# A change to a kernel

A Trainium2 kernel in raw Bass. Each change is traced through the code before it is run; then its result is given, and at the end why.

## The inputs

From the reference program:

~~~python
kernel_name = 'mk_adj_resnorm_d2_adj_r2_12f4eb'
_drawn_inputs = setup_inputs
def setup_inputs(seed: int=0):
    np.random.seed(seed)
    _w = jnp.asarray
    def _rec_inputs():
        import jax
        import jax.numpy as jnp
        _gk = jax.random.key(seed)
        x = -0.0002928 + 1 * jax.random.normal(jax.random.fold_in(_gk, 1), (16, 512, 256), jnp.float32)
        _w = (1.0 + jnp.arange(512, dtype=jnp.float32)) ** (-0.5)
        _w = _w / _w.mean()
        _pij = jnp.clip(0.0078125 * _w[:, None] * _w[None, :], 0.0, 1.0)
        _a = jax.random.uniform(jax.random.fold_in(_gk, 2), (16, 512, 512)) < _pij
        _a = jnp.logical_or(_a, jnp.eye(512, dtype=bool))
        _af = _a.astype(jnp.float32)
        _af = _af * jax.random.uniform(jax.random.fold_in(_gk, 3), (16, 512, 512), jnp.float32, 0.05, 1)
        adj = _af
        return (x, adj)
    x, adj = _rec_inputs()
    def _L0_gnn_setup():
        import jax, jax.numpy as jnp
        import numpy as np
        N = 4096
        F = 256
        C = 256
        key = jax.random.key(seed)
        k1, k2, k3 = jax.random.split(key, 3)
        X = jax.random.normal(k1, (1, N, F), dtype=jnp.float32)
        A = jax.random.uniform(k2, (1, N, N), dtype=jnp.float32)
        kernel = jax.random.normal(k3, (F, C), dtype=jnp.float32) * (1.0 / np.sqrt(F))
        bias = jnp.zeros((C,), dtype=jnp.float32)
        return {'X': X, 'A': A, 'kernel': kernel, 'bias': bias}
    _L0_gnn_all = _L0_gnn_setup()
    _L0_gnn_in = {k: v for k, v in _L0_gnn_all.items() if k in ('kernel', 'bias')}
    del _L0_gnn_all
    def _L1_gnn_setup():
        import jax, jax.numpy as jnp
        import numpy as np
        B, N, DIN, DOUT, K = (4, 1024, 256, 256, 3)
        key = jax.random.key(seed)
        ks = jax.random.split(key, 8)
        X = jax.random.normal(ks[0], (B, N, DIN), dtype=jnp.float32)
        A = jax.random.uniform(ks[1], (B, N, N), dtype=jnp.float32)
        Wv = jax.random.normal(ks[2], (DIN, DOUT), dtype=jnp.float32) * 0.02
        bv = jax.random.normal(ks[3], (DOUT,), dtype=jnp.float32) * 0.02
        aw = jax.random.normal(ks[4], (2 * DOUT, 1), dtype=jnp.float32) * 0.05
        ab = jax.random.normal(ks[5], (1,), dtype=jnp.float32) * 0.05
        Wk = jax.random.normal(ks[6], (K, DIN, DOUT), dtype=jnp.float32) * 0.02
        bk = jax.random.normal(ks[7], (K, DOUT), dtype=jnp.float32) * 0.02
        return {'X': X, 'A': A, 'Wv': Wv, 'bv': bv, 'aw': aw, 'ab': ab, 'Wk': Wk, 'bk': bk}
    _L1_gnn_all = _L1_gnn_setup()
    _L1_gnn_in = {k: v for k, v in _L1_gnn_all.items() if k in ('Wv', 'bv', 'aw', 'ab', 'Wk', 'bk')}
    del _L1_gnn_all
    return {'x': x, 'adj': adj, 'L0_gnn_kernel': _L0_gnn_in['kernel'], 'L0_gnn_bias': _L0_gnn_in['bias'], 'L1_gnn_Wv': _L1_gnn_in['Wv'], 'L1_gnn_bv': _L1_gnn_in['bv'], 'L1_gnn_aw': _L1_gnn_in['aw'], 'L1_gnn_ab': _L1_gnn_in['ab'], 'L1_gnn_Wk': _L1_gnn_in['Wk'], 'L1_gnn_bk': _L1_gnn_in['bk']}
def setup_inputs(seed=0):
    import zlib
    import numpy as np
    out = dict(_drawn_inputs(seed))
    spreads = {'L0_gnn_bias': (0.0, 0.1)}
    factors = {'L1_gnn_Wv': 2.96, 'L1_gnn_bv': 8.0, 'L1_gnn_aw': 3.019}
    for name, (base, spread) in spreads.items():
        noise = np.random.default_rng([zlib.crc32(name.encode()), seed]).standard_normal(out[name].shape)
        drawn = base * np.exp(spread * noise) if base else spread * noise
        out[name] = jnp.asarray(drawn.astype(out[name].dtype))
    for name, factor in factors.items():
        out[name] = (out[name] * factor).astype(out[name].dtype)
    return out
~~~

## The kernel

This version passes the check below. Parts that the changes do not touch are left out, as marked.

~~~python
from contextlib import ExitStack
import concourse.bass as bass
from concourse import mybir
F32 = mybir.dt.float32
F32R = mybir.dt.float32r
ALU = mybir.AluOpType
ACT = mybir.ActivationFunctionType
AX_X = mybir.AxisListType.X
P = 128
SLOPE = 0.2
NORM_EPS = 1e-5
SUM_EPS = 1e-12
def graph_layers(nc, x, adj, adj_t, kern, bias, wv, bv, aw, ab, wk, bk, out):
    G, N, F = x.shape
    NB = N // P
    FB = F // P
    FS = NB // FB
    NE = F + 2
    S_J, S_I = F, F + 1
    assert NB == 4 and FB == 2 and G % 2 == 0
    x_rows = x.rearrange("g (b p) f -> (g b) p f", p=P)
    adj_rows = adj.rearrange("g (b p) m -> (g b) p m", p=P)
    adj_t_rows = adj_t.rearrange("g (b p) m -> (g b) p m", p=P)
    out_rows = out.rearrange("g (b p) f -> (g b) p f", p=P)
    def graph_of(rows, t):
        return rows[bass.ds(t, NB), :, :].rearrange("b p f -> p b f")
    with ExitStack() as ctx:
        def sb(name, shape, dt=F32):
            return ctx.enter_context(nc.sbuf_tensor(name, shape, dt))
        def sem(name):
            return ctx.enter_context(nc.semaphore(name))
        agg_ps = [ctx.enter_context(nc.psum_tensor(f"agg_ps{f}", [P, N], F32)) for f in range(FB)]
        ring = [ctx.enter_context(nc.psum_tensor(f"ring{i}", [P, 512], F32)) for i in range(NB)]
# ... lines 34 to 40 stand in the diff
        score_bias = sb("score_bias", [P, 1])
        ident = sb("ident", [P, P])
        ones4 = sb("ones4", [P, NB])
        minus_half = sb("minus_half", [P, NB])
        a_t = [sb(f"a_t{k}", [P, NB, N]) for k in range(2)]
        a_nat = sb("a_nat", [P, NB, N])
        xin = [sb(f"xin{k}", [P, NB, F]) for k in range(2)]
        ah_hi, ah_lo = sb("ah_hi", [P, NB, N], F32R), sb("ah_lo", [P, NB, N], F32R)
        diag = sb("diag", [P, NB, P])
        deg = sb("deg", [P, NB])
        deg1 = sb("deg1", [P, NB])
        dh = [sb(f"dh{k}", [P, NB]) for k in range(2)]
        xd_hi, xd_lo = sb("xd_hi", [P, NB, F], F32R), sb("xd_lo", [P, NB, F], F32R)
        y_hi, y_lo = sb("y_hi", [P, FB, N], F32R), sb("y_lo", [P, FB, N], F32R)
        h0 = sb("h0", [P, NB, F])
        r0 = sb("r0", [P, NB, F])
        x1 = [sb(f"x1_{k}", [P, NB, F]) for k in range(2)]
        x1t_hi, x1t_lo = sb("x1t_hi", [P, FB, N], F32R), sb("x1t_lo", [P, FB, N], F32R)
        score = sb("score", [P, NB, 2])
        sj = sb("sj", [P, NB])
        sj_slope = sb("sj_slope", [P, NB])
        u0 = sb("u0", [P, NB, F])
        u1 = sb("u1", [P, NB, F])
        v2_hi, v2_lo = sb("v2_hi", [P, NB, NE], F32R), sb("v2_lo", [P, NB, F], F32R)
        exp_a = sb("exp_a", [P, NB, N])
        exp_b = sb("exp_b", [P, NB, N])
        s_hi, s_lo = sb("s_hi", [P, NB, N], F32R), sb("s_lo", [P, NB, N], F32R)
        row_sum = sb("row_sum", [P, NB])
        row_inv = sb("row_inv", [P, NB])
        v1 = sb("v1", [P, NB, F])
        v1_hi, v1_lo = sb("v1_hi", [P, NB, F], F32R), sb("v1_lo", [P, NB, F], F32R)
# ... lines 72 to 85 stand in the diff
        bv_rep = exp_b[:, 3, 0:F]
        dots = exp_b[:, 3, F:2 * F]
        bk_rep = h1[:, 0:3, :]
        ab_rep = sb("ab_rep", [P, 1])
        bv_dot = sb("bv_dot", [P, 2])
        ld_w = sem("ld_w")
        ld_at = [sem(f"ld_at{k}") for k in range(2)]
        ld_x = [sem(f"ld_x{k}") for k in range(2)]
        ld_nat = sem("ld_nat")
# ... lines 95 to 106 stand in the diff
        ah_hi_done = sem("ah_hi_done")
        xd_hi_done = sem("xd_hi_done")
        y_hi_done = sem("y_hi_done")
# ... lines 110 to 115 stand in the diff
        out_done = sem("out_done")
        xd_lo_done = sem("xd_lo_done")
        y_lo_done = sem("y_lo_done")
        h0_done = sem("h0_done")
        r0_done = sem("r0_done")
# ... lines 121 to 133 stand in the diff
        v1_done = sem("v1_done")
        v1_lo_done = sem("v1_lo_done")
        h1_done = sem("h1_done")
        r1_done = sem("r1_done")
        stat1_done = sem("stat1_done")
        agr1_done = sem("agr1_done")
        eps1_done = sem("eps1_done")
        shift1_done = sem("shift1_done")
        deg_done = sem("deg_done")
# ... lines 143 to 150 stand in the diff
            return t * 2 + (16 if k == 0 else 8)
        def diagonal(tensor, width):
            full = tensor[:, 0, 0:P]
            return bass.AP(full.tensor, full.offset, [list(full.ap[0]), [width + P, NB], [1, P]])
        block = ctx.enter_context(nc.Block())
        @block.sync
        def _(sp):
            def load_x(t, k):
                sp.dma_start(xin[k][:, :, :], graph_of(x_rows, t)).then_inc(ld_x[k], 16)
            def load_nat(t):
                sp.dma_start(a_nat[:, :, :], graph_of(adj_rows, t)).then_inc(ld_nat, 16)
            def load_at(t, k):
                sp.dma_start(a_t[k][:, :, :], graph_of(adj_t_rows, t)).then_inc(ld_at[k], 16)
            def store(t):
                sp.wait_ge(out_done, t + 4)
                sp.dma_start(graph_of(out_rows, t), y_out[:, :, :]).then_inc(out_free, 16)
            def ahead(t, k):
                sp.wait_ge(x1_done, t + 4)
# ... lines 169 to 171 left out
                sp.wait_ge(s_done, t + 4)
# ... lines 173 to 177 left out
            load_nat(4)
            load_x(4, 1)
            load_at(4, 1)
            ahead(0, 0)
            with sp.Fori(4, 4 * (G - 4) - 3, 8) as t0:
                for half in range(2):
                    t = t0 + 4 * half
                    ahead(t, 1 - half)
                    store(t - 4)
            ahead(4 * (G - 3), 1)
            for g in range(G - 4, G):
                store(4 * g)
# ... lines 190 to 216 stand in the diff
            def turn_x1(t, k, first=False):
                pe.wait_ge(x1_done, t + 4)
                for f in range(FB):
                    if not first:
                        pe.wait_ge(exp_done if f == 0 else x1t_lo_done, t)
                    for i in range(NB):
                        last = pe.transpose(turn_ps[f][:, i * P:(i + 1) * P], x1[k][:, i, f * P:(f + 1) * P],
                                            ident[:, :])
                    last.then_inc(turn_done, FS)
            def x1_rows(f, i):
                rows = slice(i * P, (i + 1) * P)
                return x1t_hi[:, f, rows], x1t_lo[:, f, rows]
            def times_w2(t, first=False):
                pe.wait_ge(x1t_lo_done, t + 4)
                for i in range(NB):
# ... lines 232 to 283 stand in the diff
                    graph(t0 + 4 * half, 1 - half)
            graph(4 * (G - 1), 1, last=True)
        @block.scalar
        def _(act):
            def high_adj(t, k, first=False):
                act.wait_ge(ld_at[k], loaded(k, t))
                if not first:
                    act.wait_ge(agg_done, t)
                act.activation(ah_hi[:, :, :], a_t[k][:, :, :], ACT.Copy).then_inc(ah_hi_done, 4)
            def row_sums(t):
                act.wait_ge(ld_nat, t * 4 + 16)
                for i in range(NB):
                    act.activation(a_nat[:, i, :], a_nat[:, i, :], ACT.Copy, accum_out=deg[:, i:i + 1])\
                       .then_inc(deg_done, 1)
            def high_xd(t, k, first=False):
                act.wait_ge(ld_x[k], loaded(k, t))
                act.wait_ge(dh_done, t + 4)
                if not first:
                    act.wait_ge(agg_done, t)
# ... lines 303 to 312 stand in the diff
                    act.activation(x1t_hi[:, f, :], turn_ps[f][:, :], ACT.Copy).then_inc(x1t_hi_done, FS)
            def high_v2(t):
                for i in range(NB):
# ... lines 316 to 323 stand in the diff
                    act.wait_ge(sj_done, t + 4)
                act.activation(exp_a[:, j, :], target_ps[:, :], ACT.Exp, bias=sj[:, j:j + 1])
                act.activation(exp_b[:, j, :], target_ps[:, :], ACT.Exp, bias=sj_slope[:, j:j + 1], scale=SLOPE)\
                   .then_inc(exp_done, 1)
# ... lines 328 to 374 stand in the diff
                for half in range(2):
                    graph(t0 + 4 * half, 1 - half)
            graph(4 * (G - 3), 1)
            graph(4 * (G - 2), 0, ahead=False)
            graph(4 * (G - 1), 1, last=True, ahead=False)
            norm_out(4 * (G - 1))
        @block.vector
        def _(dve):
            def low_xd(t, k):
                for i in range(NB):
                    dve.wait_ge(xd_hi_done, t + i + 1)
# ... lines 386 to 396 stand in the diff
                        dve.wait_ge(kern_done, t + s + 1)
                        dve.scalar_tensor_tensor(h0[:, s, :], ring[s][:, 0:F], dh[k][:, s:s + 1], bias0[:, :],
                                                 ALU.mult, ALU.add).then_inc(h0_done, 1)
                    if 1 <= s <= NB:
                        i = s - 1
                        dve.wait_ge(h0_done, t + i + 1)
                        dve.scalar_tensor_tensor(r0[:, i, :], h0[:, i, :], 0.0, xin[k][:, i, :],
                                                 ALU.max, ALU.add).then_inc(r0_done, 1)
                    if s >= 2:
                        i = s - 2
                        dve.wait_ge(r0_done, t + i + 1)
                        dve.bn_stats(stats[0][:, i, :], r0[:, i, :]).then_inc(stat0_done, 1)
            def moments(t, layer, stat_done, agr_done, eps_done):
                dve.wait_ge(stat_done, t + 4)
                dve.memset(pace[:, :], 0.0)
                for i in range(NB):
                    dve.bn_aggr(mean_var[layer][:, i, :], stats[layer][:, i, :]).then_inc(agr_done, 1)
# ... lines 414 to 424 stand in the diff
                    dve.tensor_tensor(x1t_lo[:, f, :], turn_ps[f][:, :], x1t_hi[:, f, :].bitcast(F32), ALU.subtract)\
                       .then_inc(x1t_lo_done, FS)
            def take_v2(t):
                for s in range(NB + 1):
                    if s < NB:
                        dve.wait_ge(u2_done, t + s + 1)
                        dve.tensor_copy(score[:, s, :], ring[s][:, S_J:S_I + 1]).then_inc(score_done, 1)
                    if s >= 1:
                        i = s - 1
                        dve.wait_ge(v2_hi_done, t + i + 1)
                        dve.tensor_tensor(v2_lo[:, i, :], ring[i][:, 0:F], v2_hi[:, i, 0:F].bitcast(F32),
                                          ALU.subtract).then_inc(v2_lo_done, 1)
            def source_scores(t):
                dve.wait_ge(score_done, t + 4)
# ... lines 439 to 447 stand in the diff
            def low_s(t, j):
# ... lines 449 to 464 stand in the diff
                    dve.tensor_tensor(v1_lo[:, i:i + 2, :], v1[:, i:i + 2, :], v1_hi[:, i:i + 2, :].bitcast(F32),
# ... lines 466 to 522 stand in the diff
                                             w2s_raw[:, f, F + c:F + c + 1]).then_inc(set_dve, 1)
                    done += 1
                    dve.wait_ge(set_dve, done)
                dve.tensor_tensor_reduce(dots, bv_rep, aw_rep[:, c, :], 1.0, 0.0, ALU.mult, ALU.add,
                                         bv_dot[:, c:c + 1]).then_inc(set_dve, 1)
                done += 1
                dve.wait_ge(set_dve, done)
# ... lines 530 to 558 stand in the diff
                if j == 0:
                    pool.wait_ge(ld_at[k], loaded(k, t))
                pool.wait_ge(max_done, t + j + 1)
                pool.tensor_tensor(exp_b[:, j, :], a_t[k][:, j, :], exp_a[:, j, :], ALU.mult).then_inc(s_done, 1)
            def degrees(t, k):
                pool.wait_ge(deg_done, t + 4)
# ... lines 565 to 597 stand in the diff
            pool.wait_ge(const_ready, 3)
            pool.affine_select(out=ident[:, :], in_=ident[:, :], compare_op=ALU.not_equal, fill=1.0, base=0,
                               pattern=[[-1, P]], channel_multiplier=1).then_inc(const_ready, 1)
# ... lines 601 to 608 stand in the diff
                             (aw_rep[:, 1, :], aw[F:2 * F, 0].partition_broadcast(P)),
                             (bv_rep, bv.partition_broadcast(P)),
                             (bk_rep, bk.partition_broadcast(P)),
                             (bias0[:, :], bias.partition_broadcast(P)),
# ... lines 613 to 622 stand in the diff
                    graph(t0 + 4 * half, 1 - half)
            graph(4 * (G - 3), 1)
            graph(4 * (G - 2), 0, ahead=False)
            graph(4 * (G - 1), 1, last=True, ahead=False)
            root(4 * (G - 1), 1, eps1_done, rstd1_done)
_NAMES = ['x', 'adj', 'L0_gnn_kernel', 'L0_gnn_bias', 'L1_gnn_Wv', 'L1_gnn_bv', 'L1_gnn_aw', 'L1_gnn_ab',
          'L1_gnn_Wk', 'L1_gnn_bk']
def kernel(**inputs):
    import numpy as _np
    import concourse.bacc as _bacc
    from concourse import mybir as _mybir
    from concourse.bass_utils import run_bass_kernel_spmd as _run
# ... lines 635 to 640 left out
    for name, a in given:
        arrays[f"in_{name}_dram"] = a
        args.append(nc.dram_tensor(f"in_{name}_dram", a.shape, _mybir.dt.from_np(a.dtype), kind="ExternalInput").ap())
    shape = data['x'].shape
    args.append(nc.dram_tensor("out_0_dram", shape, _mybir.dt.float32, kind="ExternalOutput").ap())
# ... lines 646 to 648 left out
~~~

## The check

Each version is built for the chip and then run in the instruction-level simulator with its race detector on. The run must end, and the outputs must be finite and agree with the reference within bounds. A version can fail by a data race, a semaphore race, a deadlock, NaN or inf, wrong values, a read of memory that it has not written, or a refusal by the build. The simulator fills memory that was never written with NaN and refuses most reads of bytes that still belong to an earlier tile. The race detector takes semaphore waits and drains, with what follows from them, as order. Queue order serves between TensorE's matmuls and transposes, except in the row-tile case below; on another engine it does not order a compute instruction's write after an earlier compute instruction's read, whatever the distance. It also counts as data races, when nothing orders them, two engines on one PSUM bank and 32-partition quadrant, reads included; two matmuls from different row tiles of one tiling mode into one bank and quadrant; and two Pool instructions in which different Q7 cores both read or both write the same 16 partitions, the cores being counted from each operand's start partition. A wait on an engine's compute instruction covers its earlier compute instructions. Most reads of SBUF or PSUM bytes last written under another tensor's name are refused, padding included.

## Change 1, to the kernel above

~~~diff
--- before.py
+++ after.py
@@ -34,7 +34,8 @@
         turn_ps = [ctx.enter_context(nc.psum_tensor(f"turn_ps{f}", [P, N], F32)) for f in range(FB)]
         target_ps = turn_ps[0]
         w2s_hi, w2s_lo = sb("w2s_hi", [P, FB, NE], F32R), sb("w2s_lo", [P, FB, NE], F32R)
-        w10_hi, w10_lo = sb("w10_hi", [P, FB, 2 * F], F32R), sb("w10_lo", [P, FB, 2 * F], F32R)
+        w1_hi, w1_lo = sb("w1_hi", [P, FB, F], F32R), sb("w1_lo", [P, FB, F], F32R)
+        w0_hi, w0_lo = sb("w0_hi", [P, FB, F], F32R), sb("w0_lo", [P, FB, F], F32R)
         kern_hi, kern_lo = sb("kern_hi", [P, FB, F], F32R), sb("kern_lo", [P, FB, F], F32R)
         bias0 = sb("bias0", [P, F])
         bias1 = sb("bias1", [P, F])
@@ -72,14 +73,15 @@
         h1 = sb("h1", [P, NB, F])
         r1 = sb("r1", [P, NB, F])
         y_out = sb("y_out", [P, NB, F])
-        shift1 = sb("shift1", [P, NB])
         stats = [sb(f"stats{k}", [P, NB, 6]) for k in range(2)]
         mean_var = [sb(f"mean_var{k}", [P, NB, 2]) for k in range(2)]
         var_eps = [sb(f"var_eps{k}", [P, NB]) for k in range(2)]
         rstd = [sb(f"rstd{k}", [P, NB]) for k in range(2)]
+        shift = [sb(f"shift{k}", [P, NB]) for k in range(2)]
         pace = sb("pace", [P, 1])
         w2s_raw = exp_a[:, 0:2, :].rearrange("p b n -> p (b n)")[:, 0:FB * NE].rearrange("p (f n) -> p f n", f=FB)
-        w10_raw = exp_b[:, 0:2, :]
+        w1_raw = exp_b[:, 0, :].rearrange("p (f n) -> p f n", f=FB)
+        w0_raw = exp_b[:, 1, :].rearrange("p (f n) -> p f n", f=FB)
         wv_raw = exp_a[:, 2, :].rearrange("p (f n) -> p f n", f=FB)
         kern_raw = exp_a[:, 3, :].rearrange("p (f n) -> p f n", f=FB)
         aw_rep = exp_b[:, 2, :].rearrange("p (k n) -> p k n", k=2)
@@ -95,12 +97,14 @@
         out_free = sem("out_free")
         const_ready = sem("const_ready")
         set_dve = sem("set_dve")
+        kernel_ready = sem("kernel_ready")
         weights_ready = sem("weights_ready")
         agg_done = sem("agg_done")
         kern_done = sem("kern_done")
         turn_done = sem("turn_done")
         u2_done = sem("u2_done")
-        u10_done = sem("u10_done")
+        uw1_done = sem("uw1_done")
+        uw0_done = sem("uw0_done")
         target_done = sem("target_done")
         sv2_done = sem("sv2_done")
         sv1_done = sem("sv1_done")
@@ -110,6 +114,8 @@
         x1t_hi_done = sem("x1t_hi_done")
         v2_hi_done = sem("v2_hi_done")
         u1_done = sem("u1_done")
+        u0_done = sem("u0_done")
+        x1_done = sem("x1_done")
         exp_done = sem("exp_done")
         s_hi_done = sem("s_hi_done")
         v1_hi_done = sem("v1_hi_done")
@@ -121,13 +127,12 @@
         stat0_done = sem("stat0_done")
         agr0_done = sem("agr0_done")
         eps0_done = sem("eps0_done")
-        x1_done = sem("x1_done")
+        shift0_done = sem("shift0_done")
         x1t_lo_done = sem("x1t_lo_done")
         score_done = sem("score_done")
         sj_done = sem("sj_done")
         v2_lo_done = sem("v2_lo_done")
-        u0_done = sem("u0_done")
-        s_done = sem("s_done")
+        max_done = sem("max_done")
         s_lo_done = sem("s_lo_done")
         sum_done = sem("sum_done")
         inv_done = sem("inv_done")
@@ -143,8 +148,10 @@
         deg1_done = sem("deg1_done")
         dh_done = sem("dh_done")
         diag_done = sem("diag_done")
+        s_done = sem("s_done")
+        low_done = sem("low_done")
         ah_lo_done = sem("ah_lo_done")
-        max_done = sem("max_done")
+        u0_bias_done = sem("u0_bias_done")
         rstd0_done = sem("rstd0_done")
         rstd1_done = sem("rstd1_done")
         def loaded(k, t):
@@ -190,27 +197,35 @@
             sp.wait_ge(out_free, 16 * (G + 1))
         @block.tensor
         def _(pe):
-            def three_passes(dst, terms, width=None):
+            def three_passes(dst, terms, start=True, stop=True):
                 for n, (l_hi, l_lo, r_hi, r_lo) in enumerate(terms):
-                    pe.matmul(dst[:, 0:r_hi.shape[-1]], l_hi, r_hi, start=(n == 0), stop=False)
+                    pe.matmul(dst[:, 0:r_hi.shape[-1]], l_hi, r_hi, start=(start and n == 0), stop=False)
                     pe.matmul(dst[:, 0:r_lo.shape[-1]], l_hi, r_lo, start=False, stop=False)
                     last = pe.matmul(dst[:, 0:r_hi.shape[-1]], l_lo, r_hi, start=False,
-                                     stop=(n == len(terms) - 1))
+                                     stop=(stop and n == len(terms) - 1))
                 return last
-            def aggregate(t, first=False):
+            def aggregate(t, between=None, first=False):
                 pe.wait_ge(ah_lo_done, t + 4)
                 pe.wait_ge(xd_lo_done, t + 4)
                 for f in range(FB):
                     if not first:
                         pe.wait_ge(y_lo_done, t - 4 + FS * (f + 1))
                     cols = slice(f * P, (f + 1) * P)
-                    three_passes(agg_ps[f], [(xd_hi[:, j, cols], xd_lo[:, j, cols], ah_hi[:, j, :], ah_lo[:, j, :])
-                                             for j in range(NB)]).then_inc(agg_done, FS)
+                    terms = [(xd_hi[:, j, cols], xd_lo[:, j, cols], ah_hi[:, j, :], ah_lo[:, j, :])
+                             for j in range(NB)]
+                    if f == 0:
+                        three_passes(agg_ps[f], terms[:1], stop=False)
+                        if between:
+                            between()
+                        last = three_passes(agg_ps[f], terms[1:], start=False)
+                    else:
+                        last = three_passes(agg_ps[f], terms)
+                    last.then_inc(agg_done, FS)
             def times_kernel(t, first=False):
                 pe.wait_ge(y_lo_done, t + 4)
                 for i in range(NB):
                     if not first:
-                        pe.wait_ge(v1_done, t - 4 + i + 1)
+                        pe.wait_ge(u1_done, t - 4 + i + 1)
                     rows = slice(i * P, (i + 1) * P)
                     three_passes(ring[i], [(y_hi[:, f, rows], y_lo[:, f, rows], kern_hi[:, f, :], kern_lo[:, f, :])
                                            for f in range(FB)]).then_inc(kern_done, 1)
@@ -232,52 +247,57 @@
                     pe.wait_ge(h0_done if first else h1_done, (t + 4 if first else t) - 4 + i + 1)
                     three_passes(ring[i], [(*x1_rows(f, i), w2s_hi[:, f, :], w2s_lo[:, f, :]) for f in range(FB)])\
                         .then_inc(u2_done, 1)
-            def times_w10(t, i):
-                pe.wait_ge(v2_lo_done, t + i + 1)
-                three_passes(ring[i], [(*x1_rows(f, i), w10_hi[:, f, :], w10_lo[:, f, :]) for f in range(FB)])\
-                    .then_inc(u10_done, 1)
+            def times_w1(t):
+                for i in range(NB):
+                    pe.wait_ge(v2_lo_done, t + i + 1)
+                    three_passes(ring[i], [(*x1_rows(f, i), w1_hi[:, f, :], w1_lo[:, f, :]) for f in range(FB)])\
+                        .then_inc(uw1_done, 1)
+            def times_w0(t):
+                for i in range(NB):
+                    pe.wait_ge(v1_done, t + i + 1)
+                    three_passes(ring[i], [(*x1_rows(f, i), w0_hi[:, f, :], w0_lo[:, f, :]) for f in range(FB)])\
+                        .then_inc(uw0_done, 1)
             def spread_targets(t):
                 pe.wait_ge(score_done, t + 4)
                 for i in range(NB):
                     last = pe.transpose(target_ps[:, i * P:(i + 1) * P],
                                         score[:, i, 1:2].to_broadcast([P, P]), ident[:, :])
                 last.then_inc(target_done, 4)
-            def times_s_v2(t):
+            def times_s_v2(t, last=False):
                 pe.wait_ge(s_lo_done, t + 4)
                 for i in range(NB):
-                    pe.wait_ge(u1_done, t + i + 1)
-                    pe.wait_ge(u0_done, t + i + 1)
+                    pe.wait_ge(u1_done if last else h0_done, (t if last else t + 4) + i + 1)
                     rows = slice(i * P, (i + 1) * P)
                     three_passes(ring[i], [(s_hi[:, j, rows], s_lo[:, j, rows], v2_hi[:, j, :], v2_lo[:, j, :])
                                            for j in range(NB)]).then_inc(sv2_done, 1)
-            def times_s_v1(t, i, last=False):
+            def times_s_v1(t, i):
                 if i == 0:
                     pe.wait_ge(v1_lo_done, t + 4)
-                if not last:
-                    pe.wait_ge(h0_done, t + 4 + i + 1)
+                pe.wait_ge(u0_done, t + i + 1)
                 rows = slice(i * P, (i + 1) * P)
                 three_passes(ring[i], [(s_hi[:, j, rows], s_lo[:, j, rows], v1_hi[:, j, :], v1_lo[:, j, :])
                                        for j in range(NB)]).then_inc(sv1_done, 1)
             def graph(t, k, first=False, last=False):
                 times_w2(t, first)
-                times_w10(t, 0)
-                spread_targets(t)
-                for i in range(1, NB):
-                    times_w10(t, i)
-                if not last:
-                    aggregate(t + 4)
-                times_s_v2(t)
+                if last:
+                    spread_targets(t)
+                else:
+                    aggregate(t + 4, between=lambda: spread_targets(t))
+                times_w1(t)
                 if not last:
                     times_kernel(t + 4)
-                for i in range(NB):
-                    times_s_v1(t, i, last)
-                    if i == 2 and not last:
+                times_s_v2(t, last)
+                times_w0(t)
+                for i in range(NB):
+                    times_s_v1(t, i)
+                    if i == 1 and not last:
                         turn_x1(t + 4, 1 - k)
             pe.wait_ge(const_ready, 4)
-            pe.wait_ge(weights_ready, 1)
             aggregate(0, first=True)
+            pe.wait_ge(kernel_ready, 1)
             times_kernel(0, first=True)
             turn_x1(0, 0, first=True)
+            pe.wait_ge(weights_ready, 1)
             graph(0, 0, first=True)
             with pe.Fori(4, 4 * (G - 2) - 3, 8) as t0:
                 for half in range(2):
@@ -303,10 +323,9 @@
                 for i in range(NB):
                     act.activation(xd_hi[:, i, :], xin[k][:, i, :], ACT.Copy, scale=dh[k][:, i:i + 1])\
                        .then_inc(xd_hi_done, 1)
-            def high_y(t):
-                for f in range(FB):
-                    act.wait_ge(agg_done, t + FS * (f + 1))
-                    act.activation(y_hi[:, f, :], agg_ps[f][:, :], ACT.Copy).then_inc(y_hi_done, FS)
+            def high_y(t, f):
+                act.wait_ge(agg_done, t + FS * (f + 1))
+                act.activation(y_hi[:, f, :], agg_ps[f][:, :], ACT.Copy).then_inc(y_hi_done, FS)
             def high_x1t(t):
                 for f in range(FB):
                     act.wait_ge(turn_done, t + FS * (f + 1))
@@ -316,8 +335,16 @@
                     act.wait_ge(score_done, t + i + 1)
                     act.activation(v2_hi[:, i, 0:F], ring[i][:, 0:F], ACT.Copy).then_inc(v2_hi_done, 1)
             def take_u1(t, i):
-                act.wait_ge(u10_done, t + i + 1)
+                act.wait_ge(uw1_done, t + i + 1)
                 act.activation(u1[:, i, :], ring[i][:, 0:F], ACT.Copy).then_inc(u1_done, 1)
+            def take_u0(t, i):
+                act.wait_ge(uw0_done, t + i + 1)
+                act.activation(u0[:, i, :], ring[i][:, 0:F], ACT.Copy).then_inc(u0_done, 1)
+            def norm_x1(t, k, i):
+                if i == 0:
+                    act.wait_ge(shift0_done, t + 4)
+                act.activation(x1[k][:, i, :], r0[:, i, :], ACT.Identity, scale=rstd[0][:, i:i + 1],
+                               bias=shift[0][:, i:i + 1]).then_inc(x1_done, 1)
             def exps(t, j):
                 if j == 0:
                     act.wait_ge(target_done, t + 4)
@@ -328,47 +355,55 @@
             def high_s(t, j):
                 act.wait_ge(s_done, t + j + 1)
                 act.activation(s_hi[:, j, :], exp_b[:, j, :], ACT.Copy).then_inc(s_hi_done, 1)
-            def high_v1(t):
-                for i in range(0, NB, 2):
-                    act.wait_ge(v1_done, t + i + 2)
-                    act.activation(v1_hi[:, i:i + 2, :], v1[:, i:i + 2, :], ACT.Copy).then_inc(v1_hi_done, 2)
+            def high_v1(t, i):
+                act.wait_ge(v1_done, t + i + 2)
+                act.activation(v1_hi[:, i:i + 2, :], v1[:, i:i + 2, :], ACT.Copy).then_inc(v1_hi_done, 2)
             def norm_out(t):
                 act.wait_ge(shift1_done, t + 4)
                 act.wait_ge(out_free, t * 4 + 16)
                 for i in range(NB):
                     act.activation(y_out[:, i, :], r1[:, i, :], ACT.Identity, scale=rstd[1][:, i:i + 1],
-                                   bias=shift1[:, i:i + 1]).then_inc(out_done, 1)
+                                   bias=shift[1][:, i:i + 1]).then_inc(out_done, 1)
             def graph(t, k, first=False, last=False, ahead=True):
                 high_v2(t)
-                if not last:
-                    high_xd(t + 4, 1 - k)
+                exps(t, 0)
+                exps(t, 1)
+                if not last:
+                    high_y(t + 4, 0)
+                exps(t, 2)
+                high_s(t, 0)
+                if not last:
+                    high_y(t + 4, 1)
                 take_u1(t, 0)
-                exps(t, 0)
-                take_u1(t, 1)
-                exps(t, 1)
-                take_u1(t, 2)
-                exps(t, 2)
-                take_u1(t, 3)
-                high_s(t, 0)
                 exps(t, 3)
                 for j in range(1, NB):
+                    take_u1(t, j)
                     high_s(t, j)
-                if not last:
-                    high_y(t + 4)
-                if not first:
-                    norm_out(t - 4)
-                high_v1(t)
                 if ahead:
                     row_sums(t + 8)
                     high_adj(t + 8, k)
+                high_v1(t, 0)
+                high_v1(t, 2)
+                for i in range(NB):
+                    take_u0(t, i)
+                    if not last:
+                        norm_x1(t + 4, 1 - k, i)
+                if ahead:
+                    high_xd(t + 8, k)
                 if not last:
                     high_x1t(t + 4)
+                if not first:
+                    norm_out(t - 4)
             row_sums(0)
             high_adj(0, 0, first=True)
             high_xd(0, 0, first=True)
             row_sums(4)
-            high_y(0)
+            high_y(0, 0)
+            high_y(0, 1)
             high_adj(4, 1)
+            for i in range(NB):
+                norm_x1(0, 0, i)
+            high_xd(4, 1)
             high_x1t(0)
             graph(0, 0, first=True)
             with act.Fori(4, 4 * (G - 4) - 3, 8) as t0:
@@ -386,11 +421,10 @@
                     dve.scalar_tensor_tensor(xd_lo[:, i, :], xin[k][:, i, :], dh[k][:, i:i + 1],
                                              xd_hi[:, i, :].bitcast(F32), ALU.mult, ALU.subtract)\
                        .then_inc(xd_lo_done, 1)
-            def low_y(t):
-                for f in range(FB):
-                    dve.wait_ge(y_hi_done, t + FS * (f + 1))
-                    dve.tensor_tensor(y_lo[:, f, :], agg_ps[f][:, :], y_hi[:, f, :].bitcast(F32), ALU.subtract)\
-                       .then_inc(y_lo_done, FS)
+            def low_y(t, f):
+                dve.wait_ge(y_hi_done, t + FS * (f + 1))
+                dve.tensor_tensor(y_lo[:, f, :], agg_ps[f][:, :], y_hi[:, f, :].bitcast(F32), ALU.subtract)\
+                   .then_inc(y_lo_done, FS)
             def layer0_out(t, k):
                 for s in range(NB + 2):
                     if s < NB:
@@ -414,11 +448,6 @@
                 dve.wait_ge(agr_done, t + 4)
                 dve.tensor_scalar(var_eps[layer][:, :], mean_var[layer][:, :, 1], NORM_EPS, None, ALU.add)\
                    .then_inc(eps_done, 4)
-            def norm_x1(t, k):
-                dve.wait_ge(rstd0_done, t + 4)
-                for i in range(NB):
-                    dve.tensor_scalar(x1[k][:, i, :], r0[:, i, :], mean_var[0][:, i, 0:1], rstd[0][:, i:i + 1],
-                                      ALU.subtract, ALU.mult).then_inc(x1_done, 1)
             def low_x1t(t):
                 for f in range(FB):
                     dve.wait_ge(x1t_hi_done, t + FS * (f + 1))
@@ -439,9 +468,6 @@
                 dve.tensor_scalar(sj[:, :], score[:, :, 0], score_bias[:, 0:1], None, ALU.add).then_inc(sj_done, 2)
                 dve.tensor_scalar(sj_slope[:, :], score[:, :, 0], score_bias[:, 0:1], SLOPE, ALU.add, ALU.mult)\
                    .then_inc(sj_done, 2)
-            def take_u0(t, i):
-                dve.wait_ge(u1_done, t + i + 1)
-                dve.tensor_tensor(u0[:, i, :], ring[i][:, F:2 * F], bias1[:, :], ALU.add).then_inc(u0_done, 1)
             def larger_exp(t, j):
                 dve.wait_ge(exp_done, t + j + 1)
                 dve.tensor_tensor(exp_a[:, j, :], exp_a[:, j, :], exp_b[:, j, :], ALU.max).then_inc(max_done, 1)
@@ -449,16 +475,15 @@
                 dve.wait_ge(s_hi_done, t + j + 1)
                 dve.tensor_tensor(s_lo[:, j, :], exp_b[:, j, :], s_hi[:, j, :].bitcast(F32), ALU.subtract)\
                    .then_inc(s_lo_done, 1)
-            def make_v1(t):
-                for i in range(NB):
-                    dve.wait_ge(sv2_done, t + i + 1)
-                    dve.tensor_scalar(row_sum[:, i:i + 1], ring[i][:, F:F + 1], SUM_EPS, None, ALU.add)\
-                       .then_inc(sum_done, 1)
-                    dve.wait_ge(sum_done, t + i + 1)
-                    dve.reciprocal(row_inv[:, i:i + 1], row_sum[:, i:i + 1]).then_inc(inv_done, 1)
-                    dve.wait_ge(inv_done, t + i + 1)
-                    dve.scalar_tensor_tensor(v1[:, i, :], ring[i][:, 0:F], row_inv[:, i:i + 1], u1[:, i, :],
-                                             ALU.mult, ALU.add).then_inc(v1_done, 1)
+            def make_v1(t, i):
+                dve.wait_ge(sv2_done, t + i + 1)
+                dve.tensor_scalar(row_sum[:, i:i + 1], ring[i][:, F:F + 1], SUM_EPS, None, ALU.add)\
+                   .then_inc(sum_done, 1)
+                dve.wait_ge(sum_done, t + i + 1)
+                dve.reciprocal(row_inv[:, i:i + 1], row_sum[:, i:i + 1]).then_inc(inv_done, 1)
+                dve.wait_ge(inv_done, t + i + 1)
+                dve.scalar_tensor_tensor(v1[:, i, :], ring[i][:, 0:F], row_inv[:, i:i + 1], u1[:, i, :],
+                                         ALU.mult, ALU.add).then_inc(v1_done, 1)
             def low_v1(t):
                 for i in range(0, NB, 2):
                     dve.wait_ge(v1_hi_done, t + i + 2)
@@ -466,57 +491,77 @@
                                       ALU.subtract).then_inc(v1_lo_done, 2)
             def make_h1(t, i):
                 dve.wait_ge(sv1_done, t + i + 1)
+                dve.wait_ge(u0_bias_done, t + i + 1)
                 dve.scalar_tensor_tensor(h1[:, i, :], ring[i][:, 0:F], row_inv[:, i:i + 1], u0[:, i, :],
                                          ALU.mult, ALU.add).then_inc(h1_done, 1)
             def layer1_out(t, k):
                 dve.wait_ge(h1_done, t + 4)
                 dve.scalar_tensor_tensor(r1[:, :, :], h1[:, :, :], 0.0, x1[k][:, :, :], ALU.max, ALU.add)\
                    .then_inc(r1_done, 4)
-                dve.wait_ge(r1_done, t + 4)
-                for i in range(NB):
-                    dve.bn_stats(stats[1][:, i, :], r1[:, i, :]).then_inc(stat1_done, 1)
-                moments(t, 1, stat1_done, agr1_done, eps1_done)
-            def shift_out(t):
-                dve.wait_ge(rstd1_done, t + 4)
-                dve.scalar_tensor_tensor(shift1[:, :], mean_var[1][:, :, 0], -1.0, rstd[1][:, :],
-                                         ALU.mult, ALU.mult).then_inc(shift1_done, 4)
-            def graph(t, k, first=False, last=False):
+            def layer1_stats(t, i):
+                if i == 0:
+                    dve.wait_ge(r1_done, t + 4)
+                for m in range(i, i + 2):
+                    dve.bn_stats(stats[1][:, m, :], r1[:, m, :]).then_inc(stat1_done, 1)
+            def shift_by(t, layer, rstd_done, shift_done):
+                dve.wait_ge(rstd_done, t + 4)
+                dve.scalar_tensor_tensor(shift[layer][:, :], mean_var[layer][:, :, 0], -1.0, rstd[layer][:, :],
+                                         ALU.mult, ALU.mult).then_inc(shift_done, 4)
+            def graph(t, k, first=False, last=False, ahead=True):
                 take_v2(t)
                 source_scores(t)
-                if not last:
-                    low_xd(t + 4, 1 - k)
-                take_u0(t, 0)
                 if not first:
                     layer1_out(t - 4, 1 - k)
-                for i in range(1, NB):
-                    take_u0(t, i)
-                    larger_exp(t, i - 1)
-                if not first:
-                    shift_out(t - 4)
+                larger_exp(t, 0)
+                if not first:
+                    layer1_stats(t - 4, 0)
+                larger_exp(t, 1)
+                if not last:
+                    low_y(t + 4, 0)
+                if not first:
+                    layer1_stats(t - 4, 2)
+                larger_exp(t, 2)
+                if not first:
+                    moments(t - 4, 1, stat1_done, agr1_done, eps1_done)
                 low_s(t, 0)
-                larger_exp(t, NB - 1)
+                if not last:
+                    low_y(t + 4, 1)
+                larger_exp(t, 3)
                 for j in range(1, NB):
                     low_s(t, j)
                 if not last:
-                    low_y(t + 4)
-                make_v1(t)
-                low_v1(t)
-                if not last:
                     layer0_out(t + 4, 1 - k)
                     moments(t + 4, 0, stat0_done, agr0_done, eps0_done)
-                    make_h1(t, 0)
-                    norm_x1(t + 4, 1 - k)
-                    make_h1(t, 1)
-                    make_h1(t, 2)
+                make_v1(t, 0)
+                if not last:
+                    shift_by(t + 4, 0, rstd0_done, shift0_done)
+                for i in range(1, NB):
+                    make_v1(t, i)
+                low_v1(t)
+                if not first:
+                    shift_by(t - 4, 1, rstd1_done, shift1_done)
+                if ahead:
+                    low_xd(t + 8, k)
+                make_h1(t, 0)
+                make_h1(t, 1)
+                make_h1(t, 2)
+                if not last:
                     low_x1t(t + 4)
-                    make_h1(t, 3)
-                else:
-                    for i in range(NB):
-                        make_h1(t, i)
+                make_h1(t, 3)
             dve.memset(v2_hi[:, :, F:F + 1].bitcast(F32), 1.0)
             dve.memset(v2_hi[:, :, F + 1:F + 2].bitcast(F32), 0.0)
+            low_xd(0, 0)
             dve.wait_ge(ld_w, 16 * 11)
-            done = 0
+            dve.tensor_copy(kern_hi[:, :, :], kern_raw).then_inc(set_dve, 1)
+            dve.wait_ge(set_dve, 1)
+            dve.tensor_tensor(kern_lo[:, :, :], kern_raw, kern_hi[:, :, :].bitcast(F32), ALU.subtract)\
+               .then_inc(kernel_ready, 1)
+            low_y(0, 0)
+            low_y(0, 1)
+            layer0_out(0, 0)
+            moments(0, 0, stat0_done, agr0_done, eps0_done)
+            shift_by(0, 0, rstd0_done, shift0_done)
+            done = 1
             for c in range(2):
                 for f in range(FB):
                     dve.tensor_tensor_reduce(dots, wv_raw[:, f, :], aw_rep[:, c, :], 1.0, 0.0, ALU.mult, ALU.add,
@@ -530,29 +575,30 @@
             dve.scalar_tensor_tensor(score_bias[:, :], bv_dot[:, 0:1], ab_rep[:, :], bv_dot[:, 1:2],
                                      ALU.add, ALU.add)
             dve.tensor_tensor(bias1[:, :], bk_rep[:, 0, :], bk_rep[:, 1, :], ALU.add)
-            for hi, raw in ((w2s_hi, w2s_raw), (w10_hi, w10_raw), (kern_hi, kern_raw)):
+            for hi, raw in ((w2s_hi, w2s_raw), (w1_hi, w1_raw), (w0_hi, w0_raw)):
                 last = dve.tensor_copy(hi[:, :, :], raw)
             last.then_inc(set_dve, 1)
             done += 1
             dve.wait_ge(set_dve, done)
             dve.tensor_tensor(bias1[:, :], bias1[:, :], bk_rep[:, 2, :], ALU.add)
-            for lo, raw, hi in ((w2s_lo, w2s_raw, w2s_hi), (w10_lo, w10_raw, w10_hi), (kern_lo, kern_raw, kern_hi)):
+            for lo, raw, hi in ((w2s_lo, w2s_raw, w2s_hi), (w1_lo, w1_raw, w1_hi), (w0_lo, w0_raw, w0_hi)):
                 last = dve.tensor_tensor(lo[:, :, :], raw, hi[:, :, :].bitcast(F32), ALU.subtract)
             last.then_inc(weights_ready, 1)
             dve.wait_ge(weights_ready, 1)
-            low_xd(0, 0)
-            low_y(0)
-            layer0_out(0, 0)
-            moments(0, 0, stat0_done, agr0_done, eps0_done)
-            norm_x1(0, 0)
+            low_xd(4, 1)
             low_x1t(0)
             graph(0, 0, first=True)
-            with dve.Fori(4, 4 * (G - 2) - 3, 8) as t0:
+            with dve.Fori(4, 4 * (G - 4) - 3, 8) as t0:
                 for half in range(2):
                     graph(t0 + 4 * half, 1 - half)
-            graph(4 * (G - 1), 1, last=True)
+            graph(4 * (G - 3), 1)
+            graph(4 * (G - 2), 0, ahead=False)
+            graph(4 * (G - 1), 1, last=True, ahead=False)
             layer1_out(4 * (G - 1), 1)
-            shift_out(4 * (G - 1))
+            layer1_stats(4 * (G - 1), 0)
+            layer1_stats(4 * (G - 1), 2)
+            moments(4 * (G - 1), 1, stat1_done, agr1_done, eps1_done)
+            shift_by(4 * (G - 1), 1, rstd1_done, shift1_done)
         @block.gpsimd
         def _(pool):
             def make_s(t, k, j):
@@ -565,33 +611,43 @@
                 pool.tensor_tensor(deg1[:, :], deg[:, :], ones4[:, :], ALU.add).then_inc(deg1_done, 4)
                 pool.wait_ge(deg1_done, t + 4)
                 pool.tensor_tensor(dh[k][:, :], deg1[:, :], minus_half[:, :], ALU.pow).then_inc(dh_done, 4)
-            def low_adj(t, k):
+            def split_diagonal(t, k):
                 pool.wait_ge(ah_hi_done, t + 4)
                 on_diagonal = ident[:, :].unsqueeze(1).to_broadcast([P, NB, P])
                 pool.tensor_tensor(diagonal(ah_hi, N), diagonal(a_t[k], N), on_diagonal, ALU.add)\
                     .then_inc(diag_done, 2)
                 pool.tensor_tensor(diag[:, :, :], diagonal(a_t[k], N), on_diagonal, ALU.add).then_inc(diag_done, 2)
-                pool.wait_ge(diag_done, t + 4)
-                pool.tensor_tensor(ah_lo[:, :, :], a_t[k][:, :, :], ah_hi[:, :, :].bitcast(F32), ALU.subtract)\
-                    .then_inc(ah_lo_done, 2)
-                pool.wait_ge(ah_lo_done, t + 2)
-                pool.tensor_tensor(diagonal(ah_lo, N), diag[:, :, :], diagonal(ah_hi, N).bitcast(F32), ALU.subtract)\
-                    .then_inc(ah_lo_done, 2)
+            def low_adj(t, k, j):
+                if j == 0:
+                    pool.wait_ge(diag_done, t + 4)
+                pool.tensor_tensor(ah_lo[:, j, :], a_t[k][:, j, :], ah_hi[:, j, :].bitcast(F32), ALU.subtract)\
+                    .then_inc(low_done, 1)
+                if j == NB - 1:
+                    pool.wait_ge(low_done, t + 4)
+                    pool.tensor_tensor(diagonal(ah_lo, N), diag[:, :, :], diagonal(ah_hi, N).bitcast(F32),
+                                       ALU.subtract).then_inc(ah_lo_done, 4)
+            def add_bias(t, i):
+                pool.wait_ge(u0_done, t + i + 1)
+                pool.tensor_tensor(u0[:, i, :], u0[:, i, :], bias1[:, :], ALU.add).then_inc(u0_bias_done, 1)
             def root(t, layer, eps_done, rstd_done):
                 pool.wait_ge(eps_done, t + 4)
                 pool.tensor_tensor(rstd[layer][:, :], var_eps[layer][:, :], minus_half[:, :], ALU.pow)\
                     .then_inc(rstd_done, 4)
             def graph(t, k, first=False, last=False, ahead=True):
-                if not first:
-                    root(t - 4, 1, eps1_done, rstd1_done)
                 for j in range(NB):
                     make_s(t, k, j)
+                if not first:
+                    root(t - 4, 1, eps1_done, rstd1_done)
                 if ahead:
                     degrees(t + 8, k)
                 if not last:
                     root(t + 4, 0, eps0_done, rstd0_done)
                 if ahead:
-                    low_adj(t + 8, k)
+                    split_diagonal(t + 8, k)
+                for i in range(NB):
+                    add_bias(t, i)
+                    if ahead:
+                        low_adj(t + 8, k, i)
             pool.memset(ident[:, :], 0.0).then_inc(const_ready, 1)
             pool.memset(ones4[:, :], 1.0).then_inc(const_ready, 1)
             pool.memset(minus_half[:, :], -0.5).then_inc(const_ready, 1)
@@ -601,8 +657,8 @@
             pool.wait_ge(const_ready, 4)
             pool.memset(y_out[:, 0, 0:1], 0.0).then_inc(out_free, 16)
             for dst, src in ((w2s_raw[:, :, 0:F], wk[2].rearrange("(f p) n -> p f n", p=P)),
-                             (w10_raw[:, :, 0:F], wk[1].rearrange("(f p) n -> p f n", p=P)),
-                             (w10_raw[:, :, F:2 * F], wk[0].rearrange("(f p) n -> p f n", p=P)),
+                             (w1_raw, wk[1].rearrange("(f p) n -> p f n", p=P)),
+                             (w0_raw, wk[0].rearrange("(f p) n -> p f n", p=P)),
                              (kern_raw, kern.rearrange("(f p) n -> p f n", p=P)),
                              (wv_raw, wv.rearrange("(f p) n -> p f n", p=P)),
                              (aw_rep[:, 0, :], aw[0:F, 0].partition_broadcast(P)),
@@ -613,10 +669,15 @@
                              (ab_rep[:, :], ab.partition_broadcast(P))):
                 pool.dma_start(dst, src).then_inc(ld_w, 16)
             degrees(0, 0)
-            low_adj(0, 0)
+            split_diagonal(0, 0)
+            for j in range(NB):
+                low_adj(0, 0, j)
             degrees(4, 1)
             root(0, 0, eps0_done, rstd0_done)
-            low_adj(4, 1)
+            split_diagonal(4, 1)
+            for j in range(NB):
+                low_adj(4, 1, j)
+            pool.wait_ge(weights_ready, 1)
             graph(0, 0, first=True)
             with pool.Fori(4, 4 * (G - 4) - 3, 8) as t0:
                 for half in range(2):
~~~

### Trace

1. Hunks in order.
- Buffers: `w10_*` becomes `w1_*` and `w0_*`. `shift1` becomes `shift[0..1]`. `w10_raw` becomes `w1_raw` and `w0_raw` (rows 0 and 1 of `exp_b`).
- Semaphores: new `kernel_ready`, `uw1_done`, `uw0_done`, `shift0_done`, `low_done`, `u0_bias_done`. `x1_done` and `u0_done` move to ACT.
- PE: `three_passes` takes start/stop; `aggregate` has a hook; `times_w1` and `times_w0` are split; ring waits and graph order change.
- ACT: `high_y` and `high_v1` are split; `take_u0`, `norm_x1` and `high_xd(t + 8)` are placed here.
- DVE: low/stat pieces are interleaved; `shift_by` and `low_xd(t + 8)` are placed; the preamble is reordered.
- Pool: `split_diagonal`, per-row `low_adj`, `add_bias`; `root(t-4,1)` comes after `make_s`; a wait on `weights_ready` is added.

2. Weights preamble. `w1_raw` is [128, 2, 256] over 512 words, matching `wk[1]` rearranged. Eleven DMAs still match `16 * 11`. `kern_hi` takes `set_dve` to 1, so `done = 1` agrees with the next wait of 2. The early `layer0_out(0, 0)` reads `bias0` after `ld_w`. Can `exps(0, j)` overwrite raw weights? It waits on `target_done`, and PE waits `weights_ready` before `graph(0, 0, first=True)`. Pool reads `bias1` after its own `weights_ready` wait, and `bias1` is written before the `lo` loop that increments it.

3. Ring banks. Take t=4, i=0.
- `times_w2` waits `h1_done` 1, the read of graph 0's S·V1.
- `times_w1` waits `v2_lo_done` 5; that DVE read follows `v2_hi_done` from ACT.
- `times_kernel(8)` waits `u1_done` 8-4+1=5, which is `take_u1(4,0)`.
- `times_s_v2(4)` waits `h0_done` 9, from `layer0_out(8)`. In the last graph (60) no kernel pass runs, and the wait becomes `u1_done` 61.
- `times_w0` waits `v1_done` 5.
- `times_s_v1` waits `u0_done` 5.

Every overwrite of a ring bank follows its reader. The first graph's `times_w2(0)` waits `h0_done` 1 to 4, which also holds.

4. Split aggregate. The first call has start true on n=0 and stop false. The second has start false, and stop on its last term. Does the hook disturb accumulation? `spread_targets` writes `target_ps`, which is `turn_ps[0]`, a bank apart from `agg_ps[0]`; per the Trainium skill's PSUM page, `first_mm` clears only the bank containing its output. Banks number 2+4+2=8. Earlier readers of `turn_ps[0]` are behind `x1t_lo_done, t + 4` in `times_w2`. No dependency is lost there.

5. `x1` on ACT. `norm_x1(t+4)` reads `r0`, `rstd[0]`, `shift[0]`. It waits `shift0_done`, and DVE waited `rstd0_done` before that, so Pool's write is ordered too. Who overwrites `r0`? `layer0_out(t+8)` in DVE graph t+4, after `low_x1t(t+4)` waited `x1t_hi_done`, which ACT issues after `norm_x1`. The same chain guards `shift[0]` and, through `eps0_done`, `rstd[0]`. For t=0 the preamble's `low_x1t(0)` serves. The old contents of `x1[1-k]` were read by `layer1_out(t-4)`, early in DVE graph t, before `shift_by(t+4,0)`. Identity with per-partition scale and bias is legal on ScalarE.

6. Reload of `xin` and `a_nat`. `ahead` waits `x1_done`; this now implies `shift0_done`, hence `layer0_out`'s reads. In ACT order `row_sums(t+8)` precedes `norm_x1(t+4)`, so `x1_done` t+8 also follows that use of `a_nat`. The exact loads in `ahead` are left out.

7. `xd`, `ah`, `dh`. `high_xd(8,0)` in graph 0 waits `agg_done` 8, set by `aggregate(4)`, which itself waited `xd_lo_done` 8. `low_xd(8)` waits `xd_hi_done` 9 to 12. `dh[0]` is rewritten by `degrees(8,0)` after `make_s(0)`, whose `max_done` follows `layer0_out(0)`. `deg1` is rewritten after `row_sums(8)`, behind `high_xd(4,1)`, which waits `dh_done` 8. In `low_adj`, four `low_done` increments precede the diagonal rewrite. `diag` is reused only after `ah_hi_done`, which ACT issues after `agg_done`, which follows `ah_lo_done`.

8. `u0`. ACT writes row i, Pool adds `bias1` after `u0_done`, DVE reads after `u0_bias_done`. Is the next `take_u0` ordered after `make_h1(t,i)`? It waits `uw0_done`, which follows `v1_done` of the next graph, later on DVE than `make_h1(t)`. `u1`: `uw1_done` follows `v2_lo_done`, after the earlier `make_v1`. All operands start at partition 0, so the Q7 cores do not mix partitions.

9. Layer 1 norm. `layer1_out(t-4)` rewrites `r1`; `norm_out(t-8)` read it at the end of ACT graph t-4. `take_v2(t)` waits `v2_hi_done`, issued later on ACT, so this is ordered. `mean_var[1]`, `shift[1]` and, through `eps1_done`, `rstd[1]` follow the same chain.

10. `x1t`. `high_x1t(t+4)` waits `turn_done`, issued after `times_w0(t)`, the last reader. The turn waits `exp_done` t+4 for bank 0 and `x1t_lo_done` t+4 for bank 1.

11. Deadlock, middle trip. DVE `shift_by(t+4,0)` sits before `make_v1(t,1)`. It needs `root(t+4,0)`, behind `degrees(t+8)`, which needs ACT `row_sums(t+8)`. ACT reaches that after `high_s(t,3)`, needing `max_done`, `s_done` and `uw1_done` among others, none behind `shift_by`. `root(t-4,1)` needs `moments(t-4,1)`, before `low_s` on DVE. `high_adj(t+8)` needs `load_at` after `s_done`. `norm_x1` in the `take_u0` loop needs `shift0_done`, needing `root(t+4,0)` and, of the `make_v1` calls, only `make_v1(t,0)`. PE's `turn_x1` after i=1 needs all of `x1_done`; `times_w0` has already completed all rows. `make_h1(2)` before `low_x1t` needs PE i=2, which follows the turn without waiting on `low_x1t`. `split_diagonal` ahead of `add_bias` waits ACT `high_adj`, issued before `high_v1`. Stores: `norm_out(t-4)` needs the store of t-8, behind `ahead(t-4)`, satisfied in the previous graph. No cycle.

12. Deadlock, ends. Preamble: `shift_by(0,0)` needs `root(0,0)`, behind `degrees(4,1)`, which needs `row_sums(4)`, before `high_y(0, 0)` on ACT; closed. DVE loop: `Fori(4, 45, 8)` covers 4 to 48, then 52, 56, 60. `low_xd(t+8)` ends at 60, as do ACT's and Pool's lookaheads. Space: the large tensors sum to about 185,000 bytes per partition, well under 208 KiB.

13. Forecast: no fault was found. The riskiest new access is ACT's `norm_x1` reading `r0` while DVE later rewrites it, closed by `dve.wait_ge(x1t_hi_done, t + FS * (f + 1))`. The residual risk is a long cross-engine cycle or an unseen line. The version is expected to pass.

Verdict before the run: it passes the check (chance of passing: 88 in 100).

### Result

The version failed with a data race.

~~~text
RaceCondition: Single-core race (core 0)
WRITE(r1) without proper synchronization with prior op READ(r1) which is Activation instruction #745, but this WRITE is only synchronized with Activation instructions through #744.
Prior Instruction I-1750 : ACT Activation wait:S[out_free]>=240 out=[dt.float32@y_out_set:[[1024, 128], [1, 256]]] in=[dt.float32@r1_set:[[1024, 128], [1, 256]], dt.float32@shift1_set:[[4, 128], [1, 1]], dt.float32@rstd1_set:[[4, 128], [1, 1]], 0] func=ActivationFunctionType.Identity  update:S[out_done]++1
Current Instruction I-2666 : DVE TensorScalarPtr out=[dt.float32@r1_set:[[1024, 128], [1, 1024]]] in=[dt.float32@h1_set:[[1024, 128], [1, 1024]], 0, dt.float32@x1_1_set:[[1024, 128], [1, 1024]]] op0=AluOpType.max reverse0=False op1=AluOpType.add reverse1=False apply_transpose=False is_tensor_scalar_addr=False is_scalar_tensor_tensor=True is_tensor_tensor_scan=False negate_second_output=False  update:S[r1_done]+=4
~~~

## Trying a fix

The prior line's `S[out_free]>=240` gives t = 56 in `norm_out`: its first activation reads row 0 of `r1` in the last ACT graph, t = 60. The current line writes all of `r1` and reads `x1_1`: the tail's `layer1_out(4 * (G - 1), 1)`. The change moved `norm_out(t - 4)` from before `high_v1(t)` to the end of the ACT graph. The tail waits `h1_done` 64, which reaches ACT only through `take_u0(60, 3)`, #744; #745 follows it. Step 9's order comes from `take_v2` of the next graph, and after graph 60 there is none. The tail needs a wait on `norm_out(56)`. `out_done` stands at 60 after its four rows. The same wait covers the tail's rewrites of `shift[1]`, `mean_var[1]` and, through `eps1_done`, `rstd[1]`; elsewhere `v2_hi_done` still gives this order.

~~~diff
--- before.py
+++ after.py
@@ -595,4 +595,5 @@
             graph(4 * (G - 2), 0, ahead=False)
             graph(4 * (G - 1), 1, last=True, ahead=False)
+            dve.wait_ge(out_done, 4 * (G - 1))
             layer1_out(4 * (G - 1), 1)
             layer1_stats(4 * (G - 1), 0)
~~~

`out_done` reaches 60 with the fourth row of `norm_out(56)`, so every read of `r1` and `shift[1]` precedes the tail's writes. That activation needs `shift1_done` 60, given inside DVE graph 60, and `out_free` 240, given by the store of t = 52; neither needs the tail, so no cycle arises. The increments to 64 follow `shift1_done` 64, after the new wait. No memory is added. A fault later in the tail or in a left-out line remains possible. Chance of passing: 90 in 100.

The patched version passed the check.

The run confirms that the tail's missing wait was the fault and that no deadlock or second fault follows from the wait; the patched version was not run on a chip. The patch cures the fault and keeps the whole change. It gives up only a start of the last `layer1_out` beside `norm_out(56)`, which is the overlap that the race consisted of. The printed lines show no other place to mend.

## Why change 1 failed

The deciding rule: a write on one engine needs a wait that covers another engine's earlier read. The check's race detector applies it, and the Trainium skill's architecture page calls unsynchronised access a real hazard, because the engines run independently. A chip could therefore store wrong rows for graph 56; not run.

Before the change, `norm_out(56)` preceded `high_v1(60)`, and `low_v1` waited on `v1_hi_done`.

The trace in hindsight. Step 9 went wrong. It closed `r1` with "`take_v2(t)` waits `v2_hi_done`, issued later on ACT, so this is ordered", and extended that to `mean_var[1]`, `shift[1]` and `rstd[1]`. The argument holds only for calls inside `graph`.

Step 12, on the ends, counted the DVE loop and the lookaheads but never placed the tail's writes against `norm_out(56)`. Listing ACT's graph 60 from its end would have shown it: the `take_u0` rows, no `high_xd`, `norm_x1` or `high_x1t`, then `norm_out(56)`, with no later increment that DVE waits on before it writes `r1`.

In the patched version, `root(60, ...)` is covered because it follows DVE's `eps1_done`, and `shift_by` because it comes later on DVE. The recounted space total, about 185,000 bytes, stands.

To carry over. When a change moves a read later in its engine's per-graph order, recheck the unrolled tail: a wait belonging to the next graph protects nothing after the last one. Check each trailing call's writes against the other engine's final instructions.
